# A change to a kernel

A Trainium2 kernel in raw Bass. Each change is traced through the code before it is run; then its result is given, and at the end why.

## The inputs

From the reference program:

~~~python
kernel_name = 'mk_dlrm_tower_d1_rec_r8_0ac960'
~~~

The reference program's inputs, by name, type and shape:

~~~text
dense_ctx: float32 [512, 16]
ids: int32 [512, 39]
tbl_0: float32 [125000, 16]
tbl_1: float32 [1250, 16]
tbl_2: float32 [12500, 16]
tbl_3: float32 [1000, 16]
tbl_4: float32 [1250, 16]
tbl_5: float32 [1250, 16]
tbl_6: float32 [1000, 16]
tbl_7: float32 [1000, 16]
tbl_8: float32 [12500, 16]
tbl_9: float32 [1000, 16]
tbl_10: float32 [12500, 16]
tbl_11: float32 [12500, 16]
tbl_12: float32 [125000, 16]
tbl_13: float32 [12500, 16]
tbl_14: float32 [1250, 16]
tbl_15: float32 [125000, 16]
tbl_16: float32 [12500, 16]
tbl_17: float32 [1000, 16]
tbl_18: float32 [12500, 16]
tbl_19: float32 [125000, 16]
tbl_20: float32 [1000, 16]
tbl_21: float32 [12500, 16]
tbl_22: float32 [12500, 16]
tbl_23: float32 [1250, 16]
tbl_24: float32 [125000, 16]
tbl_25: float32 [12500, 16]
tbl_26: float32 [1000, 16]
tbl_27: float32 [1000, 16]
tbl_28: float32 [12500, 16]
tbl_29: float32 [1250, 16]
tbl_30: float32 [1250, 16]
tbl_31: float32 [125000, 16]
tbl_32: float32 [1000, 16]
tbl_33: float32 [125000, 16]
tbl_34: float32 [12500, 16]
tbl_35: float32 [125000, 16]
tbl_36: float32 [1250, 16]
tbl_37: float32 [1000, 16]
tbl_38: float32 [125000, 16]
W_top1: float32 [272, 512]
b_top1: float32 [512]
W_top2: float32 [512, 256]
b_top2: float32 [256]
W_top3: float32 [256, 1]
L0_rec_w0: float32 [39, 39, 128]
L0_rec_w1: float32 [39, 64, 128]
L0_rec_w2: float32 [39, 64, 128]
L0_rec_b0: float32 [128]
L0_rec_b1: float32 [128]
L0_rec_b2: float32 [128]
~~~

## The kernel

This version passes the check below. Parts that the changes do not touch are left out, as marked.

~~~python
import concourse.bass as bass
from concourse import mybir
from contextlib import ExitStack
BATCH, FIELDS, DIM = 512, 39, 16
PART = 128
OUT = 128
KEEP = OUT // 2
SUB = 32
N = DIM * SUB
CHUNKS = BATCH // SUB
BY = PART // SUB
GATHERS = -(-FIELDS // BY)
ROT = FIELDS // 2 + 1
ROT_PER_TILE = PART // FIELDS
T0 = -(-ROT // ROT_PER_TILE)
TURN = FIELDS + 1
ROWS0 = ROT_PER_TILE * TURN
LAST0 = (ROT - (T0 - 1) * ROT_PER_TILE) * TURN
T1 = -(-FIELDS // 2)
SKEW = 11
LAST = T1 - 1
TIMES = 5
LINES = TIMES * FIELDS
GT = 2
G0 = -(-T0 // GT)
G1 = T1 // GT
SPLIT = {0: (1,), 1: (2, 4, 6, 8), 2: (2, 5, 8)}
GROUPS = {0: G0, 1: G1, 2: G1}
WHOLE_SLOTS = 4
RAW_SLOTS = 2
PART_SLOTS = 4
LAG = 2
SECTION = 4
SECTIONS = T1 // SECTION
STORES = 2 * BY
FOLDS = 3
H1, H2, DENSE = 512, 256, 16
def tiles_of(layer, g):
    return range(GT * g, min(T0 if layer == 0 else T1 - 1, GT * g + GT))
def whole_tiles(layer):
    return [t for g in range(GROUPS[layer]) if g not in SPLIT[layer] for t in tiles_of(layer, g)]
def split_tiles(layer):
    return [t for g in SPLIT[layer] for t in tiles_of(layer, g)]
def tower(nc, A, fields, out):
    fp32, fp32r, i32 = mybir.dt.float32, mybir.dt.float32r, mybir.dt.int32
    ALU, ACT = mybir.AluOpType, mybir.ActivationFunctionType
    RELU = ACT.Relu
    with ExitStack() as ctx:
        def sb(name, shape, dt=fp32):
            return ctx.enter_context(nc.sbuf_tensor(name, shape, dt))
        def bank(name):
            return ctx.enter_context(nc.psum_tensor(name, [PART, N], fp32))
        def sem(name):
            return ctx.enter_context(nc.semaphore(name))
        W = {n: len(whole_tiles(n)) for n in range(3)}
        P0, P1, P2 = (len(split_tiles(n)) for n in range(3))
        PARTS = P0 + P1 + P2 + 2
        w = [sb(f"w{n}", [PART, W[n], OUT]) for n in range(3)]
        w_high = sb("w_high", [PART, PARTS, OUT], fp32r)
        w_low = sb("w_low", [PART, PARTS, OUT], fp32r)
        wt3 = sb("wt3", [PART, H2 // PART])
        bias = sb("bias", [PART, 3])
        bt1 = sb("bt1", [PART, H1 // PART])
# ... lines 64 to 68 left out
        emb = [sb(f"emb{n}", [PART, GATHERS * DIM]) for n in range(2)]
        xt = sb("xt", [PART, 2, PART])
        rot = sb("rot", [PART, T0, N])
        rep = sb("rep", [ROWS0, N])
        bc = [sb(f"bc{n}", [PART, T1, N]) for n in range(2)]
        whole = sb("whole", [PART, WHOLE_SLOTS, GT, N])
        raw = sb("raw", [PART, RAW_SLOTS, GT, N])
        high = sb("high", [PART, PART_SLOTS, GT, N], fp32r)
        low = sb("low", [PART, PART_SLOTS, GT, N], fp32r)
        stack_raw = sb("stack_raw", [PART, N])
        stack = sb("stack", [PART, N], fp32r)
# ... lines 80 to 83 left out
        denseT = sb("denseT", [DENSE, BATCH])
        rows = bc[1][:, :, :].rearrange("p a n -> p (a n)").rearrange("p (t s) -> p t s", s=OUT)
        to_split = rows[:, 0:PARTS, :]
        w0_rev = rows[:, PARTS:PARTS + T0, :]
        wt1 = bc[0][:, 0:2, :]
        wt1_dense = bc[0][0:DENSE, 2, :]
        wt2 = bc[0][:, 3:5, :].rearrange("p a (b n) -> p (a b) n", n=H2)
# ... lines 91 to 94 left out
        xk = [bank(f"xk{n}") for n in range(2)]
        tp = bank("tp")
        top = [bank(f"top{n}") for n in range(2)]
        left0 = top[1][0:ROWS0, :]
        h1_banks = (top[0], top[1], tp, z[0])
        ids_in = sem("ids_in")
        w0_in = sem("w0_in")
# ... lines 102 to 108 left out
        w0_ready = sem("w0_ready")
        w_high_ready = sem("w_high_ready")
        w_low_ready = sem("w_low_ready")
        rows_ready = sem("rows_ready")
        gathered = [sem(f"gathered{n}") for n in range(2)]
        transposed = sem("transposed")
        xt_ready = sem("xt_ready")
        stored = sem("stored")
        rep_in = sem("rep_in")
        left_ready = sem("left_ready")
        rot_first = sem("rot_first")
        rot_rest = sem("rot_rest")
        bc_in = [[sem(f"bc_in{b}_{n}") for n in range(SECTIONS)] for b in range(2)]
        whole_ready = sem("whole_ready")
        whole_free = sem("whole_free")
        raw_ready = sem("raw_ready")
        high_ready = sem("high_ready")
        low_ready = sem("low_ready")
        parts_free = sem("parts_free")
        stack_ready = sem("stack_ready")
        stack_high = sem("stack_high")
        stack_low = sem("stack_low")
        stack_free = sem("stack_free")
# ... lines 132 to 143 left out
        written = sem("written")
        block = ctx.enter_context(nc.Block())
        CHUNK_ROWS = LINES * N
        ROWS = (ROWS0, PART, PART)
        PHASES = range(1, CHUNKS)
        IN = range(CHUNKS)
        STEPS = [(0, 0), (1, 0), (0, 1), (2, 0), (0, 2), (1, 1)]
        STEPS += [(layer, p + 2 - layer) for p in PHASES for layer in range(3) if p + 2 - layer in IN]
        EACH = [(layer, c, g) for layer, c in STEPS for g in range(GROUPS[layer])]
        WHOLE_NO = {x: n for n, x in enumerate(x for x in EACH if x[2] not in SPLIT[x[0]])}
        SPLIT_NO = {x: n for n, x in enumerate(x for x in EACH if x[2] in SPLIT[x[0]])}
        STACK_NO = {x: n for n, x in enumerate(x for x in STEPS if x[0])}
        FOLDED = [(0, 0), (1, 0), (0, 1), (0, 2), (1, 1)]
        FOLDED += [x for p in range(1, CHUNKS + 1) for x in ((2, p - 1), (0, p + 2), (1, p + 1)) if x[1] in IN]
        FOLD_NO = {x: n for n, x in enumerate(FOLDED)}
        PART_AT = {(layer, t): n for n, (layer, t) in enumerate((m, t) for m in range(3) for t in split_tiles(m))}
        WHOLE_AT = {(m, t): n for m in range(3) for n, t in enumerate(whole_tiles(m))}
        def wholes_to(layer, c, g):
            return max(WHOLE_NO[layer, c, h] for h in range(g + 1) if h not in SPLIT[layer]) + 1
        def splits_to(layer, c, g):
            return max(SPLIT_NO[layer, c, h] for h in range(g + 1) if h in SPLIT[layer]) + 1
        def layer0_read(engine, c):
            engine.wait_ge(whole_ready, wholes_to(0, c, G0 - 1))
            engine.wait_ge(raw_ready, splits_to(0, c, G0 - 1))
        def store_rows(queue, c, part):
            at, turns, again = c * CHUNK_ROWS, GATHERS * N, FIELDS * N
            first, width = (0, PART) if part == 0 else (PART // DIM, (GATHERS - PART // DIM) * DIM)
            for f in range(BY):
                if part and f == BY - 1:
                    width = (FIELDS - f * GATHERS - first) * DIM
                queue.dma_start(bass.AP(fields.tensor, at + f * turns + first * N, [[SUB, width], [again, TIMES], [1, SUB]]),
                                xt[0:width, part, None, f * SUB:(f + 1) * SUB].to_broadcast([width, TIMES, SUB])).then_inc(stored, 16)
        @block.sync
        def _(sp):
            sp.dma_start(ids_all[:, :, :], A["ids"]).then_inc(ids_in, 16)
            sp.dma_start(w[0][0:ROWS0, :, :], A["w0_whole"].rearrange("(t p) s -> p t s", p=ROWS0)).then_inc(w0_in, 16)
            sp.dma_start(to_split[0:ROWS0, 0:P0, :], A["w0_split"].rearrange("(t p) s -> p t s", p=ROWS0)).then_inc(w0_in, 16)
            sp.dma_start(w0_rev[0:ROWS0, :, :], A["w0_rev"].rearrange("(t p) s -> p t s", p=ROWS0)).then_inc(w0_in, 16)
            sp.dma_start(to_split[:, P0:PARTS, :], A["w12_split"].rearrange("(t p) s -> p t s", p=PART)).then_inc(split_in, 16)
            for layer in (1, 2):
                sp.dma_start(w[layer][:, :, :], A[f"w{layer}_whole"].rearrange("(t p) s -> p t s", p=PART)).then_inc(w12_in, 16)
# ... lines 185 to 190 left out
            def load_rotations(c):
                at = c * CHUNK_ROWS
                if c > 1:
                    sp.wait_ge(left_ready, c - 1)
                elif c:
                    layer0_read(sp, 0)
                for r in range(ROT_PER_TILE):
                    src = bass.AP(fields.tensor, at, [[N, TURN], [1, N]])
                    sp.dma_start(rep[r * TURN:(r + 1) * TURN, :], src).then_inc(rep_in, 16)
                if c > 1:
                    layer0_read(sp, c - 1)
                for first, last, arrived in ((0, GT, rot_first), (GT, T0, rot_rest)):
                    src = bass.AP(fields.tensor, at + first * ROT_PER_TILE * N, [[N, PART], [ROT_PER_TILE * N, last - first], [1, N]])
                    sp.dma_start(rot[:, first:last, :], src).then_inc(arrived, 16)
            def load_broadcasts(c, sections=range(SECTIONS)):
                at, b = c * CHUNK_ROWS, c % 2
                if c == 1:
                    sp.wait_ge(w0_ready, 2)
                    sp.wait_ge(w_high_ready, 2)
                    sp.wait_ge(w_low_ready, 2)
                for n in sections:
                    first, end = SECTION * n, min(LAST, SECTION * (n + 1))
                    if c >= 2:
                        g = (end - 1) // GT
                        sp.wait_ge(whole_ready, wholes_to(2, c - 2, g))
                        if g >= SPLIT[2][0]:
                            sp.wait_ge(raw_ready, splits_to(2, c - 2, g))
                    src = bass.AP(fields.tensor, at + (SKEW * first % FIELDS) * N, [[N, PART], [SKEW * N, end - first], [1, N]])
                    sp.dma_start(bc[b][:, first:end, :], src).then_inc(bc_in[b][n], 16)
                if SECTIONS - 1 not in sections:
                    return
                if c >= 2:
                    sp.wait_ge(stack_ready, STACK_NO[2, c - 2] + 1)
                for half in range(2):
                    src = bass.AP(fields.tensor, at + (SKEW * LAST % FIELDS) * N, [[N, KEEP], [1, N]])
                    sp.dma_start(bc[b][half * KEEP:(half + 1) * KEEP, LAST, :], src).then_inc(bc_in[b][SECTIONS - 1], 16)
# ... lines 227 to 250 left out
        def _(pool):
# ... lines 252 to 258 left out
            def gather(c):
                if c >= 2:
                    pool.wait_ge(transposed, c - 1)
                for j in range(GATHERS):
                    pool.indirect_dma_start(emb[c % 2][:, j * DIM:(j + 1) * DIM], None, A["tables"],
                                            bass.IndirectOffsetOnAxis(rows_all[:, c, j:j + 1], 0)).then_inc(gathered[c % 2], 16)
            def landed(c):
                pool.wait_ge(gathered[c % 2], (c // 2 + 1) * 16 * GATHERS)
            issued = {"folds": 0, "stacks": 0}
            def own_done():
                if issued["folds"]:
                    pool.wait_ge(folded, FOLDS * issued["folds"])
                if issued["stacks"]:
                    pool.wait_ge(stack_low, issued["stacks"])
            def stack_part(layer, c):
                own_done()
                pool.wait_ge(stack_high, STACK_NO[layer, c] + 1)
                pool.tensor_tensor(stack[KEEP:PART, :], stack_raw[KEEP:PART, :], stack[KEEP:PART, :], ALU.subtract).then_inc(stack_low, 1)
                issued["stacks"] += 1
            def fold(layer, c):
                n = FOLDS * FOLD_NO[layer, c]
                part = (slice(0, KEEP), slice(KEEP, PART), slice(0, PART))[layer]
                column = layer // 2
                src, width = direct[column], N // 2
                own_done()
                pool.wait_ge(d_ready[layer], c + 1)
                pool.tensor_tensor(halves[0][part, :], src[part, 0:width], src[part, width:2 * width], ALU.add).then_inc(d_free[layer], 1)
                pool.wait_ge(d_free[layer], c + 1)
                pool.tensor_tensor(halves[1][part, :], halves[0][part, 0:width // 2], halves[0][part, width // 2:width], ALU.add).then_inc(folded, 1)
                pool.wait_ge(folded, n + 1)
                pool.tensor_tensor(halves[2][part, :], halves[1][part, 0:width // 4], halves[1][part, width // 4:width // 2], ALU.add).then_inc(folded, 1)
                pool.wait_ge(folded, n + 2)
                pool.tensor_tensor(logits[part, column, c * SUB:(c + 1) * SUB], halves[2][part, 0:SUB], halves[2][part, SUB:2 * SUB], ALU.add).then_inc(folded, 1)
                issued["folds"] += 1
# ... lines 293 to 310 left out
            for p in range(1, CHUNKS + 1):
                if p + 4 in IN:
                    own_done()
                    gather(p + 4)
                    landed(p + 4)
                fold(2, p - 1)
                if p + 1 in IN:
                    stack_part(1, p + 1)
                if p + 2 in IN:
                    fold(0, p + 2)
# ... lines 321 to 325 left out
        def _(act):
# ... lines 327 to 334 left out
            def turned(c):
                act.wait_ge(transposed, c + 1)
                if c:
                    act.wait_ge(stored, c * 16 * STORES)
                rest = GATHERS * DIM - PART
                act.activation(xt[:, 0, :], tp[:, 0:PART], ACT.Copy).then_inc(xt_ready, 1)
                act.activation(xt[0:rest, 1, :], tp[0:rest, PART:2 * PART], ACT.Copy).then_inc(xt_ready, 1)
            def left_factor(c):
                act.wait_ge(rep_in, (c + 1) * 16 * ROT_PER_TILE)
                layer0_read(act, c - 1)
                act.activation(left0, rep[:, :], ACT.Copy).then_inc(left_ready, 1)
            def high_part(layer, c, g):
                k, m = SPLIT_NO[layer, c, g], ROWS[layer]
                act.wait_ge(raw_ready, k + 1)
                if k >= PART_SLOTS:
                    act.wait_ge(parts_free, k + 1 - PART_SLOTS)
                act.activation(high[0:m, k % PART_SLOTS], raw[0:m, k % RAW_SLOTS], ACT.Copy).then_inc(high_ready, 1)
            def stack_part(layer, c):
                n = STACK_NO[layer, c]
                act.wait_ge(stack_ready, n + 1)
                if n:
                    act.wait_ge(stack_free, n)
                act.activation(stack[:, :], stack_raw[:, :], ACT.Copy).then_inc(stack_high, 1)
            def kept(layer):
                for half in range(2):
                    act.activation(xk[layer][half * KEEP:(half + 1) * KEEP, :], z[layer][0:KEEP, :], RELU, bias=bias[0:KEEP, layer:layer + 1]).then_inc(x_ready[layer], 1)
            def layer0_out(c):
                act.wait_ge(whole_free, wholes_to(0, c, G0 - 1))
                if c:
                    act.wait_ge(d_free[0], c)
                act.activation(direct[0][0:KEEP, :], z[0][KEEP:OUT, :], RELU, bias=bias[KEEP:OUT, 0:1]).then_inc(d_ready[0], 1)
                if c:
                    act.wait_ge(stack_ready, STACK_NO[1, c - 1] + 1)
                kept(0)
            def layer1_direct(c):
                act.wait_ge(stack_free, STACK_NO[1, c] + 1)
                if c:
                    act.wait_ge(d_free[1], c)
                act.activation(direct[0][KEEP:OUT, :], z[1][KEEP:OUT, :], RELU, bias=bias[KEEP:OUT, 1:2]).then_inc(d_ready[1], 1)
            def layer1_kept(c):
                if c:
                    act.wait_ge(stack_ready, STACK_NO[2, c - 1] + 1)
                kept(1)
            def layer2_out(c):
                act.wait_ge(stack_free, STACK_NO[2, c] + 1)
                if c:
                    act.wait_ge(d_free[2], c)
                act.activation(direct[1][:, :], z[2][:, :], RELU, bias=bias[:, 2:3]).then_inc(d_ready[2], 1)
            act.wait_ge(small_in, 64)
            act.wait_ge(dense_t, 1)
            act.activation(denseT[:, :], top[0][0:DENSE, :], ACT.Copy).then_inc(dense_ready, 1)
            act.wait_ge(w0_ready, 2)
            act.activation(w_high[0:ROWS0, 0:P0, :], to_split[0:ROWS0, 0:P0, :], ACT.Copy).then_inc(w_high_ready, 1)
            act.wait_ge(split_in, 16)
            act.activation(w_high[:, P0:PARTS, :], to_split[:, P0:PARTS, :], ACT.Copy).then_inc(w_high_ready, 1)
            turned(0)
            act.wait_ge(xt_ready, 2)
            store_rows(act, 0, 1)
            turned(1)
            for g in SPLIT[0]:
                high_part(0, 0, g)
            layer0_out(0)
            for g in SPLIT[1]:
                high_part(1, 0, g)
            stack_part(1, 0)
# ... lines 400 to 402 left out
            turned(2)
            for g in SPLIT[0]:
                high_part(0, 1, g)
            layer0_out(1)
            for g in SPLIT[2]:
                high_part(2, 0, g)
            stack_part(2, 0)
            left_factor(2)
            for g in SPLIT[0]:
                high_part(0, 2, g)
            high_part(1, 1, SPLIT[1][0])
            turned(3)
            for g in SPLIT[1][1:]:
                high_part(1, 1, g)
# ... lines 417 to 421 left out
            for p in range(1, CHUNKS + 1):
                if p + 2 in IN:
                    for g in SPLIT[0]:
                        high_part(0, p + 2, g)
                layer2_out(p - 1)
                if p + 1 in IN:
                    high_part(1, p + 1, SPLIT[1][0])
                if p + 3 in IN:
                    turned(p + 3)
# ... lines 431 to 458 left out
            act.activation(y, xk[0][0:1, :], ACT.Copy).then_inc(y_ready, 1)
        @block.vector
        def _(dve):
            dve.wait_ge(w0_in, 48)
            nc.vector.tensor_tensor(w[0][0:ROWS0, :, :], w[0][0:ROWS0, :, :], w0_rev[0:ROWS0, 0:W[0], :], ALU.add).then_inc(w0_ready, 1)
            nc.vector.tensor_tensor(to_split[0:ROWS0, 0:P0, :], to_split[0:ROWS0, 0:P0, :], w0_rev[0:ROWS0, W[0]:T0, :], ALU.add).then_inc(w0_ready, 1)
            dve.wait_ge(w_high_ready, 1)
            dve.wait_ge(w0_ready, 2)
            nc.vector.tensor_tensor(w_low[0:ROWS0, 0:P0, :], to_split[0:ROWS0, 0:P0, :], w_high[0:ROWS0, 0:P0, :], ALU.subtract).then_inc(w_low_ready, 1)
            dve.wait_ge(split_in, 16)
            dve.wait_ge(w_high_ready, 2)
            nc.vector.tensor_tensor(w_low[:, P0:PARTS, :], to_split[:, P0:PARTS, :], w_high[:, P0:PARTS, :], ALU.subtract).then_inc(w_low_ready, 1)
            pending = []
            def low_part(layer, c, g):
                k, m = SPLIT_NO[layer, c, g], ROWS[layer]
                dve.wait_ge(high_ready, k + 1)
                nc.vector.tensor_tensor(low[0:m, k % PART_SLOTS], raw[0:m, k % RAW_SLOTS], high[0:m, k % PART_SLOTS], ALU.subtract).then_inc(low_ready, 1)
            def lows(age):
                for x in pending:
                    x[0] += 1
                while pending and pending[0][0] >= age:
                    low_part(*pending.pop(0)[1])
            def product(layer, c, g, left, right):
                m = ROWS[layer]
                if g in SPLIT[layer]:
                    k = SPLIT_NO[layer, c, g]
                    if k >= RAW_SLOTS:
                        dve.wait_ge(low_ready, k + 1 - RAW_SLOTS)
                    nc.vector.tensor_tensor(raw[0:m, k % RAW_SLOTS], left, right, ALU.mult).then_inc(raw_ready, 1)
                    pending.append([-1, (layer, c, g)])
                else:
                    n = WHOLE_NO[layer, c, g]
                    if n >= WHOLE_SLOTS:
                        dve.wait_ge(whole_free, n + 1 - WHOLE_SLOTS)
                    tiles = tiles_of(layer, g)
                    rows = LAST0 if layer == 0 and T0 - 1 in tiles else m
                    nc.vector.tensor_tensor(whole[0:rows, n % WHOLE_SLOTS, 0:len(tiles)], left, right, ALU.mult).then_inc(whole_ready, 1)
            def layer0(c):
                if c:
                    dve.wait_ge(left_ready, c)
                else:
                    dve.wait_ge(rep_in, 16 * ROT_PER_TILE)
                left = left0 if c else rep
                dve.wait_ge(rot_first, (c + 1) * 16)
                for g in range(G0):
                    if g == 1:
                        dve.wait_ge(rot_rest, (c + 1) * 16)
                    tiles = tiles_of(0, g)
                    m = LAST0 if T0 - 1 in tiles else ROWS0
                    product(0, c, g, rot[0:m, tiles[0]:tiles[-1] + 1, :], left[0:m, None, :].to_broadcast([m, len(tiles), N]))
                    lows(LAG)
            def fields_layer(layer, c):
                b, x = c % 2, xk[layer - 1]
                dve.wait_ge(x_ready[layer - 1], 2 * (c + 1))
                for g in range(G1):
                    if layer == 1 and g % (SECTION // GT) == 0:
                        n = g // (SECTION // GT)
                        dve.wait_ge(bc_in[b][n], (c // 2 + 1) * (16 if n < SECTIONS - 1 else 48))
                    tiles = tiles_of(layer, g)
                    product(layer, c, g, bc[b][:, tiles[0]:tiles[-1] + 1, :], x[:, None, :].to_broadcast([PART, len(tiles), N]))
                    lows(LAG)
                n = STACK_NO[layer, c]
                if n:
                    dve.wait_ge(stack_low, n)
                nc.vector.tensor_tensor(stack_raw[:, :], bc[b][:, LAST, :], x[:, :], ALU.mult).then_inc(stack_ready, 1)
                lows(LAG)
# ... lines 525 to 531 left out
        def _(pe):
            def transposes(c):
                pe.wait_ge(gathered[c % 2], (c // 2 + 1) * 16 * GATHERS)
                if c:
                    pe.wait_ge(xt_ready, 2 * c)
                nc.tensor.transpose(tp[:, 0:PART], emb[c % 2][:, 0:PART], ident[:, :])
                rest = GATHERS * DIM - PART
                nc.tensor.transpose(tp[0:rest, PART:2 * PART], emb[c % 2][:, PART:PART + rest], ident[:, :]).then_inc(transposed, 1)
            def split_group(layer, c, g):
                k, m = SPLIT_NO[layer, c, g], ROWS[layer]
                pe.wait_ge(low_ready, k + 1)
                for u, t in enumerate(tiles_of(layer, g)):
                    n, out_z = PART_AT[layer, t], z[layer][:, :]
                    nc.tensor.matmul(out_z, w_high[0:m, n, :], high[0:m, k % PART_SLOTS, u], start=False, stop=False)
                    nc.tensor.matmul(out_z, w_low[0:m, n, :], high[0:m, k % PART_SLOTS, u], start=False, stop=False)
                    ins = nc.tensor.matmul(out_z, w_high[0:m, n, :], low[0:m, k % PART_SLOTS, u], start=False, stop=False)
                ins.then_inc(parts_free, 1)
            def whole_group(layer, c, g):
                k = WHOLE_NO[layer, c, g]
                pe.wait_ge(whole_ready, k + 1)
                for u, t in enumerate(tiles_of(layer, g)):
                    m = LAST0 if layer == 0 and t == T0 - 1 else ROWS[layer]
                    ins = nc.tensor.matmul(z[layer][:, :], w[layer][0:m, WHOLE_AT[layer, t], :], whole[0:m, k % WHOLE_SLOTS, u],
                                           start=(t == 0), stop=(layer == 0 and t == T0 - 1))
                ins.then_inc(whole_free, 1)
            def stacked(layer, c):
                n = PARTS - 3 + layer
                pe.wait_ge(stack_low, STACK_NO[layer, c] + 1)
                nc.tensor.matmul(z[layer][:, :], w_high[:, n, :], stack[:, :], start=False, stop=False)
                nc.tensor.matmul(z[layer][:, :], w_low[:, n, :], stack[:, :], start=False, stop=True).then_inc(stack_free, 1)
            def one_layer(layer, c):
                if c:
                    pe.wait_ge(d_ready[layer], c)
                    if layer < 2:
                        pe.wait_ge(x_ready[layer], 2 * c)
                for g in range(GROUPS[layer]):
                    if g in SPLIT[layer]:
                        split_group(layer, c, g)
                    else:
                        whole_group(layer, c, g)
                    if (layer, c, g) == (0, 0, 0):
                        transposes(1)
                if layer:
                    stacked(layer, c)
            pe.wait_ge(ident_ready, 1)
            pe.wait_ge(small_in, 64)
            for j in range(BATCH // PART):
                ins = nc.tensor.transpose(top[0][0:DENSE, j * PART:(j + 1) * PART], dense[:, j, :], ident[:, :])
            ins.then_inc(dense_t, 1)
            transposes(0)
            pe.wait_ge(w0_ready, 2)
            pe.wait_ge(w12_in, 32)
            pe.wait_ge(w_low_ready, 2)
            for layer, c in STEPS:
                one_layer(layer, c)
                if layer and c == 0:
# ... lines 588 to 621 left out
def kernel(**inputs):
# ... lines 623 to 627 left out
    given = {k: _np.ascontiguousarray(v) for k, v in inputs.items()
             if k not in ("L0_rec_w0", "L0_rec_w1", "L0_rec_w2", "ids") and not k.startswith("tbl_")}
# ... lines 630 to 638 left out
    base[0:FIELDS] = starts[0:FIELDS]
    given["base"] = _np.repeat(base.reshape(BY, GATHERS), SUB, axis=0)
    w0 = _np.asarray(inputs["L0_rec_w0"])
    r, i = _np.arange(ROT)[:, None], _np.arange(FIELDS)[None, :]
    j = (i + r) % FIELDS
    fwd, rev = _np.zeros((2, T0 * ROT_PER_TILE, TURN, OUT), w0.dtype)
    fwd[0:ROT, 0:FIELDS] = w0[i + 0 * r, j]
    rev[1:ROT, 0:FIELDS] = w0[j, i + 0 * r][1:]
    fwd, rev = fwd.reshape(T0, ROWS0, OUT), rev.reshape(T0, ROWS0, OUT)
    given["w0_whole"] = _np.ascontiguousarray(fwd[whole_tiles(0)].reshape(-1, OUT))
    given["w0_split"] = _np.ascontiguousarray(fwd[split_tiles(0)].reshape(-1, OUT))
    given["w0_rev"] = _np.ascontiguousarray(rev[whole_tiles(0) + split_tiles(0)].reshape(-1, OUT))
    t, p = _np.arange(T1)[:, None], _np.arange(PART)[None, :]
    p = _np.where(t == LAST, p % KEEP, p)
    field, channel = (SKEW * t + p) % FIELDS, p % KEEP
# ... lines 654 to 658 left out
    for name, a in given.items():
        arrays["in_" + name] = a
        aps[name] = nc.dram_tensor("in_" + name, a.shape, _mybir.dt.from_np(a.dtype), kind="ExternalInput").ap()
    fields = nc.dram_tensor("fields", (CHUNKS * LINES * N,), _mybir.dt.float32).ap()
    out = nc.dram_tensor("out_y", (BATCH, 1), _mybir.dt.float32, kind="ExternalOutput").ap()
# ... lines 664 to 667 left out
~~~

## The check

Each version is built for the chip and then run in the instruction-level simulator with its race detector on. The run must end, and the outputs must be finite and agree with the reference within bounds. A version can fail by a data race, a semaphore race, a deadlock, NaN or inf, wrong values, a read of memory that it has not written, or a refusal by the build. The simulator fills memory that was never written with NaN and refuses most reads of bytes that still belong to an earlier tile.

## Change 1, to the kernel above

~~~diff
--- before.py
+++ after.py
@@ -10,12 +10,14 @@
 CHUNKS = BATCH // SUB
 BY = PART // SUB
 GATHERS = -(-FIELDS // BY)
-ROT = FIELDS // 2 + 1
-ROT_PER_TILE = PART // FIELDS
-T0 = -(-ROT // ROT_PER_TILE)
-TURN = FIELDS + 1
-ROWS0 = ROT_PER_TILE * TURN
-LAST0 = (ROT - (T0 - 1) * ROT_PER_TILE) * TURN
+RUNS0 = ((0, 6), (FIELDS, 10), (2 * FIELDS, 37), (3 * FIELDS, 0))
+RIGHT0 = (10, 11, 12, 13, 28, 29)
+T0 = len(RIGHT0)
+REST = ((11, 11, 17), (11, 10, 18))
+REST_ROWS = sum(length for _, _, length in REST)
+COPIES = 3
+REST_ALL = slice(0, COPIES * REST_ROWS)
+REST_LOW = slice(KEEP, KEEP + REST_ROWS)
 T1 = -(-FIELDS // 2)
 SKEW = 11
 LAST = T1 - 1
@@ -30,6 +32,8 @@
 RAW_SLOTS = 2
 PART_SLOTS = 4
 LAG = 2
+REST_BY_VECTOR = 3
+REST_AFTER = (1, 7)
 SECTION = 4
 SECTIONS = T1 // SECTION
 STORES = 2 * BY
@@ -37,6 +41,8 @@
 H1, H2, DENSE = 512, 256, 16
 def tiles_of(layer, g):
     return range(GT * g, min(T0 if layer == 0 else T1 - 1, GT * g + GT))
+def left0_field(p):
+    return (p + [distance for first, distance in RUNS0 if first <= p][-1]) % FIELDS
 def whole_tiles(layer):
     return [t for g in range(GROUPS[layer]) if g not in SPLIT[layer] for t in tiles_of(layer, g)]
 def split_tiles(layer):
@@ -56,8 +62,8 @@
         P0, P1, P2 = (len(split_tiles(n)) for n in range(3))
         PARTS = P0 + P1 + P2 + 2
         w = [sb(f"w{n}", [PART, W[n], OUT]) for n in range(3)]
-        w_high = sb("w_high", [PART, PARTS, OUT], fp32r)
-        w_low = sb("w_low", [PART, PARTS, OUT], fp32r)
+        w_high = sb("w_high", [PART, PARTS + 1, OUT], fp32r)
+        w_low = sb("w_low", [PART, PARTS + 1, OUT], fp32r)
         wt3 = sb("wt3", [PART, H2 // PART])
         bias = sb("bias", [PART, 3])
         bt1 = sb("bt1", [PART, H1 // PART])
@@ -69,7 +75,8 @@
         emb = [sb(f"emb{n}", [PART, GATHERS * DIM]) for n in range(2)]
         xt = sb("xt", [PART, 2, PART])
         rot = sb("rot", [PART, T0, N])
-        rep = sb("rep", [ROWS0, N])
+        rest = sb("rest", [COPIES * REST_ROWS, 2, N])
+        rep = sb("rep", [PART, N])
         bc = [sb(f"bc{n}", [PART, T1, N]) for n in range(2)]
         whole = sb("whole", [PART, WHOLE_SLOTS, GT, N])
         raw = sb("raw", [PART, RAW_SLOTS, GT, N])
@@ -84,7 +91,8 @@
         denseT = sb("denseT", [DENSE, BATCH])
         rows = bc[1][:, :, :].rearrange("p a n -> p (a n)").rearrange("p (t s) -> p t s", s=OUT)
         to_split = rows[:, 0:PARTS, :]
-        w0_rev = rows[:, PARTS:PARTS + T0, :]
+        w0_rev = rows[:, PARTS:PARTS + T0 + 2, :]
+        rest_w = rows[:, PARTS + T0 + 2:PARTS + T0 + 4, :]
         wt1 = bc[0][:, 0:2, :]
         wt1_dense = bc[0][0:DENSE, 2, :]
         wt2 = bc[0][:, 3:5, :].rearrange("p a (b n) -> p (a b) n", n=H2)
@@ -95,7 +103,7 @@
         xk = [bank(f"xk{n}") for n in range(2)]
         tp = bank("tp")
         top = [bank(f"top{n}") for n in range(2)]
-        left0 = top[1][0:ROWS0, :]
+        left0 = top[1][:, :]
         h1_banks = (top[0], top[1], tp, z[0])
         ids_in = sem("ids_in")
         w0_in = sem("w0_in")
@@ -109,6 +117,7 @@
         w0_ready = sem("w0_ready")
         w_high_ready = sem("w_high_ready")
         w_low_ready = sem("w_low_ready")
+        rest_w_ready = sem("rest_w_ready")
         rows_ready = sem("rows_ready")
         gathered = [sem(f"gathered{n}") for n in range(2)]
         transposed = sem("transposed")
@@ -118,6 +127,7 @@
         left_ready = sem("left_ready")
         rot_first = sem("rot_first")
         rot_rest = sem("rot_rest")
+        rest_in = sem("rest_in")
         bc_in = [[sem(f"bc_in{b}_{n}") for n in range(SECTIONS)] for b in range(2)]
         whole_ready = sem("whole_ready")
         whole_free = sem("whole_free")
@@ -144,7 +154,6 @@
         written = sem("written")
         block = ctx.enter_context(nc.Block())
         CHUNK_ROWS = LINES * N
-        ROWS = (ROWS0, PART, PART)
         PHASES = range(1, CHUNKS)
         IN = range(CHUNKS)
         STEPS = [(0, 0), (1, 0), (0, 1), (2, 0), (0, 2), (1, 1)]
@@ -152,7 +161,8 @@
         EACH = [(layer, c, g) for layer, c in STEPS for g in range(GROUPS[layer])]
         WHOLE_NO = {x: n for n, x in enumerate(x for x in EACH if x[2] not in SPLIT[x[0]])}
         SPLIT_NO = {x: n for n, x in enumerate(x for x in EACH if x[2] in SPLIT[x[0]])}
-        STACK_NO = {x: n for n, x in enumerate(x for x in STEPS if x[0])}
+        STACK_NO = {x: n for n, x in enumerate(STEPS)}
+        REST_BEHIND = {STEPS[n + 1]: x[1] for n, x in enumerate(STEPS[:-1]) if x[0] == 0 and x[1]}
         FOLDED = [(0, 0), (1, 0), (0, 1), (0, 2), (1, 1)]
         FOLDED += [x for p in range(1, CHUNKS + 1) for x in ((2, p - 1), (0, p + 2), (1, p + 1)) if x[1] in IN]
         FOLD_NO = {x: n for n, x in enumerate(FOLDED)}
@@ -165,6 +175,15 @@
         def layer0_read(engine, c):
             engine.wait_ge(whole_ready, wholes_to(0, c, G0 - 1))
             engine.wait_ge(raw_ready, splits_to(0, c, G0 - 1))
+            engine.wait_ge(stack_ready, STACK_NO[0, c] + 1)
+        def load_rest(queue, c):
+            for copy in range(COPIES):
+                row = copy * REST_ROWS
+                for field, distance, length in REST:
+                    for side, first in enumerate((field, field + distance)):
+                        src = bass.AP(fields.tensor, c * CHUNK_ROWS + first * N, [[N, length], [1, N]])
+                        queue.dma_start(rest[row:row + length, side, :], src).then_inc(rest_in, 16)
+                    row += length
         def store_rows(queue, c, part):
             at, turns, again = c * CHUNK_ROWS, GATHERS * N, FIELDS * N
             first, width = (0, PART) if part == 0 else (PART // DIM, (GATHERS - PART // DIM) * DIM)
@@ -176,9 +195,10 @@
         @block.sync
         def _(sp):
             sp.dma_start(ids_all[:, :, :], A["ids"]).then_inc(ids_in, 16)
-            sp.dma_start(w[0][0:ROWS0, :, :], A["w0_whole"].rearrange("(t p) s -> p t s", p=ROWS0)).then_inc(w0_in, 16)
-            sp.dma_start(to_split[0:ROWS0, 0:P0, :], A["w0_split"].rearrange("(t p) s -> p t s", p=ROWS0)).then_inc(w0_in, 16)
-            sp.dma_start(w0_rev[0:ROWS0, :, :], A["w0_rev"].rearrange("(t p) s -> p t s", p=ROWS0)).then_inc(w0_in, 16)
+            sp.dma_start(w[0][:, :, :], A["w0_whole"].rearrange("(t p) s -> p t s", p=PART)).then_inc(w0_in, 16)
+            sp.dma_start(to_split[:, 0:P0, :], A["w0_split"].rearrange("(t p) s -> p t s", p=PART)).then_inc(w0_in, 16)
+            sp.dma_start(rest_w, A["w0_rest"].rearrange("(t p) s -> p t s", p=PART)).then_inc(w0_in, 16)
+            sp.dma_start(w0_rev, A["w0_rev"].rearrange("(t p) s -> p t s", p=PART)).then_inc(w0_in, 16)
             sp.dma_start(to_split[:, P0:PARTS, :], A["w12_split"].rearrange("(t p) s -> p t s", p=PART)).then_inc(split_in, 16)
             for layer in (1, 2):
                 sp.dma_start(w[layer][:, :, :], A[f"w{layer}_whole"].rearrange("(t p) s -> p t s", p=PART)).then_inc(w12_in, 16)
@@ -194,20 +214,22 @@
                     sp.wait_ge(left_ready, c - 1)
                 elif c:
                     layer0_read(sp, 0)
-                for r in range(ROT_PER_TILE):
-                    src = bass.AP(fields.tensor, at, [[N, TURN], [1, N]])
-                    sp.dma_start(rep[r * TURN:(r + 1) * TURN, :], src).then_inc(rep_in, 16)
+                for (first, distance), (end, _) in zip(RUNS0, RUNS0[1:] + ((PART, 0),)):
+                    src = bass.AP(fields.tensor, at + (first + distance) % FIELDS * N, [[N, end - first], [1, N]])
+                    sp.dma_start(rep[first:end, :], src).then_inc(rep_in, 16)
                 if c > 1:
                     layer0_read(sp, c - 1)
-                for first, last, arrived in ((0, GT, rot_first), (GT, T0, rot_rest)):
-                    src = bass.AP(fields.tensor, at + first * ROT_PER_TILE * N, [[N, PART], [ROT_PER_TILE * N, last - first], [1, N]])
-                    sp.dma_start(rot[:, first:last, :], src).then_inc(arrived, 16)
+                for t in range(0, T0, GT):
+                    src = bass.AP(fields.tensor, at + RIGHT0[t] * N, [[N, PART], [(RIGHT0[t + 1] - RIGHT0[t]) * N, GT], [1, N]])
+                    sp.dma_start(rot[:, t:t + GT, :], src).then_inc(rot_rest if t else rot_first, 16)
+                if c:
+                    load_rest(sp, c)
             def load_broadcasts(c, sections=range(SECTIONS)):
                 at, b = c * CHUNK_ROWS, c % 2
                 if c == 1:
-                    sp.wait_ge(w0_ready, 2)
-                    sp.wait_ge(w_high_ready, 2)
-                    sp.wait_ge(w_low_ready, 2)
+                    sp.wait_ge(w0_ready, 3)
+                    sp.wait_ge(w_high_ready, 3)
+                    sp.wait_ge(w_low_ready, 3)
                 for n in sections:
                     first, end = SECTION * n, min(LAST, SECTION * (n + 1))
                     if c >= 2:
@@ -271,10 +293,11 @@
                 if issued["stacks"]:
                     pool.wait_ge(stack_low, issued["stacks"])
             def stack_part(layer, c):
+                n, lower = STACK_NO[layer, c], slice(KEEP, PART) if layer else REST_LOW
                 own_done()
-                pool.wait_ge(stack_high, STACK_NO[layer, c] + 1)
-                pool.tensor_tensor(stack[KEEP:PART, :], stack_raw[KEEP:PART, :], stack[KEEP:PART, :], ALU.subtract).then_inc(stack_low, 1)
-                issued["stacks"] += 1
+                pool.wait_ge(stack_high, n + 1)
+                pool.tensor_tensor(stack[lower, :], stack_raw[lower, :], stack[lower, :], ALU.subtract).then_inc(stack_low, 1)
+                issued["stacks"] = n + 1
             def fold(layer, c):
                 n = FOLDS * FOLD_NO[layer, c]
                 part = (slice(0, KEEP), slice(KEEP, PART), slice(0, PART))[layer]
@@ -314,6 +337,8 @@
                     gather(p + 4)
                     landed(p + 4)
                 fold(2, p - 1)
+                if p + 2 in IN:
+                    stack_part(0, p + 2)
                 if p + 1 in IN:
                     stack_part(1, p + 1)
                 if p + 2 in IN:
@@ -340,26 +365,26 @@
                 act.activation(xt[:, 0, :], tp[:, 0:PART], ACT.Copy).then_inc(xt_ready, 1)
                 act.activation(xt[0:rest, 1, :], tp[0:rest, PART:2 * PART], ACT.Copy).then_inc(xt_ready, 1)
             def left_factor(c):
-                act.wait_ge(rep_in, (c + 1) * 16 * ROT_PER_TILE)
+                act.wait_ge(rep_in, (c + 1) * 16 * len(RUNS0))
                 layer0_read(act, c - 1)
                 act.activation(left0, rep[:, :], ACT.Copy).then_inc(left_ready, 1)
             def high_part(layer, c, g):
-                k, m = SPLIT_NO[layer, c, g], ROWS[layer]
+                k = SPLIT_NO[layer, c, g]
                 act.wait_ge(raw_ready, k + 1)
                 if k >= PART_SLOTS:
                     act.wait_ge(parts_free, k + 1 - PART_SLOTS)
-                act.activation(high[0:m, k % PART_SLOTS], raw[0:m, k % RAW_SLOTS], ACT.Copy).then_inc(high_ready, 1)
+                act.activation(high[:, k % PART_SLOTS], raw[:, k % RAW_SLOTS], ACT.Copy).then_inc(high_ready, 1)
             def stack_part(layer, c):
-                n = STACK_NO[layer, c]
+                n, filled = STACK_NO[layer, c], slice(0, PART) if layer else REST_ALL
                 act.wait_ge(stack_ready, n + 1)
                 if n:
                     act.wait_ge(stack_free, n)
-                act.activation(stack[:, :], stack_raw[:, :], ACT.Copy).then_inc(stack_high, 1)
+                act.activation(stack[filled, :], stack_raw[filled, :], ACT.Copy).then_inc(stack_high, 1)
             def kept(layer):
                 for half in range(2):
                     act.activation(xk[layer][half * KEEP:(half + 1) * KEEP, :], z[layer][0:KEEP, :], RELU, bias=bias[0:KEEP, layer:layer + 1]).then_inc(x_ready[layer], 1)
             def layer0_out(c):
-                act.wait_ge(whole_free, wholes_to(0, c, G0 - 1))
+                act.wait_ge(stack_free, STACK_NO[0, c] + 1)
                 if c:
                     act.wait_ge(d_free[0], c)
                 act.activation(direct[0][0:KEEP, :], z[0][KEEP:OUT, :], RELU, bias=bias[KEEP:OUT, 0:1]).then_inc(d_ready[0], 1)
@@ -384,15 +409,21 @@
             act.wait_ge(dense_t, 1)
             act.activation(denseT[:, :], top[0][0:DENSE, :], ACT.Copy).then_inc(dense_ready, 1)
             act.wait_ge(w0_ready, 2)
-            act.activation(w_high[0:ROWS0, 0:P0, :], to_split[0:ROWS0, 0:P0, :], ACT.Copy).then_inc(w_high_ready, 1)
+            act.activation(w_high[:, 0:P0, :], to_split[:, 0:P0, :], ACT.Copy).then_inc(w_high_ready, 1)
+            act.wait_ge(w0_ready, 3)
+            act.activation(w_high[:, PARTS, :], rest_w[:, 0, :], ACT.Copy)
+            act.activation(w_low[:, PARTS, :], rest_w[:, 1, :], ACT.Copy).then_inc(w_high_ready, 1)
             act.wait_ge(split_in, 16)
             act.activation(w_high[:, P0:PARTS, :], to_split[:, P0:PARTS, :], ACT.Copy).then_inc(w_high_ready, 1)
             turned(0)
             act.wait_ge(xt_ready, 2)
             store_rows(act, 0, 1)
-            turned(1)
+            act.wait_ge(stored, 16 * STORES)
+            load_rest(act, 0)
             for g in SPLIT[0]:
                 high_part(0, 0, g)
+            turned(1)
+            stack_part(0, 0)
             layer0_out(0)
             for g in SPLIT[1]:
                 high_part(1, 0, g)
@@ -403,6 +434,7 @@
             turned(2)
             for g in SPLIT[0]:
                 high_part(0, 1, g)
+            stack_part(0, 1)
             layer0_out(1)
             for g in SPLIT[2]:
                 high_part(2, 0, g)
@@ -410,6 +442,7 @@
             left_factor(2)
             for g in SPLIT[0]:
                 high_part(0, 2, g)
+            stack_part(0, 2)
             high_part(1, 1, SPLIT[1][0])
             turned(3)
             for g in SPLIT[1][1:]:
@@ -424,6 +457,8 @@
                     for g in SPLIT[0]:
                         high_part(0, p + 2, g)
                 layer2_out(p - 1)
+                if p + 2 in IN:
+                    stack_part(0, p + 2)
                 if p + 1 in IN:
                     high_part(1, p + 1, SPLIT[1][0])
                 if p + 3 in IN:
@@ -459,54 +494,69 @@
             act.activation(y, xk[0][0:1, :], ACT.Copy).then_inc(y_ready, 1)
         @block.vector
         def _(dve):
-            dve.wait_ge(w0_in, 48)
-            nc.vector.tensor_tensor(w[0][0:ROWS0, :, :], w[0][0:ROWS0, :, :], w0_rev[0:ROWS0, 0:W[0], :], ALU.add).then_inc(w0_ready, 1)
-            nc.vector.tensor_tensor(to_split[0:ROWS0, 0:P0, :], to_split[0:ROWS0, 0:P0, :], w0_rev[0:ROWS0, W[0]:T0, :], ALU.add).then_inc(w0_ready, 1)
+            dve.wait_ge(w0_in, 64)
+            nc.vector.tensor_tensor(w[0][:, :, :], w[0][:, :, :], w0_rev[:, 0:W[0], :], ALU.add).then_inc(w0_ready, 1)
+            nc.vector.tensor_tensor(to_split[:, 0:P0, :], to_split[:, 0:P0, :], w0_rev[:, W[0]:T0, :], ALU.add).then_inc(w0_ready, 1)
+            nc.vector.tensor_tensor(rest_w, rest_w, w0_rev[:, T0:T0 + 2, :], ALU.add).then_inc(w0_ready, 1)
             dve.wait_ge(w_high_ready, 1)
             dve.wait_ge(w0_ready, 2)
-            nc.vector.tensor_tensor(w_low[0:ROWS0, 0:P0, :], to_split[0:ROWS0, 0:P0, :], w_high[0:ROWS0, 0:P0, :], ALU.subtract).then_inc(w_low_ready, 1)
+            nc.vector.tensor_tensor(w_low[:, 0:P0, :], to_split[:, 0:P0, :], w_high[:, 0:P0, :], ALU.subtract).then_inc(w_low_ready, 1)
+            dve.wait_ge(w_high_ready, 2)
+            dve.wait_ge(w0_ready, 3)
+            nc.vector.tensor_tensor(w_low[:, PARTS, :], rest_w[:, 1, :], w_low[:, PARTS, :], ALU.subtract).then_inc(w_low_ready, 1)
+            dve.wait_ge(w_low_ready, 2)
+            nc.vector.tensor_tensor(w_high[:, PARTS, :], w_high[:, PARTS, :], w_low[:, PARTS, :], ALU.add).then_inc(rest_w_ready, 1)
             dve.wait_ge(split_in, 16)
-            dve.wait_ge(w_high_ready, 2)
+            dve.wait_ge(w_high_ready, 3)
             nc.vector.tensor_tensor(w_low[:, P0:PARTS, :], to_split[:, P0:PARTS, :], w_high[:, P0:PARTS, :], ALU.subtract).then_inc(w_low_ready, 1)
             pending = []
             def low_part(layer, c, g):
-                k, m = SPLIT_NO[layer, c, g], ROWS[layer]
+                k = SPLIT_NO[layer, c, g]
                 dve.wait_ge(high_ready, k + 1)
-                nc.vector.tensor_tensor(low[0:m, k % PART_SLOTS], raw[0:m, k % RAW_SLOTS], high[0:m, k % PART_SLOTS], ALU.subtract).then_inc(low_ready, 1)
+                nc.vector.tensor_tensor(low[:, k % PART_SLOTS], raw[:, k % RAW_SLOTS], high[:, k % PART_SLOTS], ALU.subtract).then_inc(low_ready, 1)
             def lows(age):
                 for x in pending:
                     x[0] += 1
                 while pending and pending[0][0] >= age:
                     low_part(*pending.pop(0)[1])
             def product(layer, c, g, left, right):
-                m = ROWS[layer]
                 if g in SPLIT[layer]:
                     k = SPLIT_NO[layer, c, g]
                     if k >= RAW_SLOTS:
                         dve.wait_ge(low_ready, k + 1 - RAW_SLOTS)
-                    nc.vector.tensor_tensor(raw[0:m, k % RAW_SLOTS], left, right, ALU.mult).then_inc(raw_ready, 1)
+                    nc.vector.tensor_tensor(raw[:, k % RAW_SLOTS], left, right, ALU.mult).then_inc(raw_ready, 1)
                     pending.append([-1, (layer, c, g)])
                 else:
                     n = WHOLE_NO[layer, c, g]
                     if n >= WHOLE_SLOTS:
                         dve.wait_ge(whole_free, n + 1 - WHOLE_SLOTS)
                     tiles = tiles_of(layer, g)
-                    rows = LAST0 if layer == 0 and T0 - 1 in tiles else m
-                    nc.vector.tensor_tensor(whole[0:rows, n % WHOLE_SLOTS, 0:len(tiles)], left, right, ALU.mult).then_inc(whole_ready, 1)
+                    nc.vector.tensor_tensor(whole[:, n % WHOLE_SLOTS, 0:len(tiles)], left, right, ALU.mult).then_inc(whole_ready, 1)
             def layer0(c):
                 if c:
                     dve.wait_ge(left_ready, c)
                 else:
-                    dve.wait_ge(rep_in, 16 * ROT_PER_TILE)
+                    dve.wait_ge(rep_in, 16 * len(RUNS0))
                 left = left0 if c else rep
                 dve.wait_ge(rot_first, (c + 1) * 16)
                 for g in range(G0):
                     if g == 1:
-                        dve.wait_ge(rot_rest, (c + 1) * 16)
+                        dve.wait_ge(rot_rest, (c + 1) * 16 * (G0 - 1))
                     tiles = tiles_of(0, g)
-                    m = LAST0 if T0 - 1 in tiles else ROWS0
-                    product(0, c, g, rot[0:m, tiles[0]:tiles[-1] + 1, :], left[0:m, None, :].to_broadcast([m, len(tiles), N]))
+                    product(0, c, g, rot[:, tiles[0]:tiles[-1] + 1, :], left[:, None, :].to_broadcast([PART, len(tiles), N]))
                     lows(LAG)
+                n = STACK_NO[0, c]
+                if n:
+                    dve.wait_ge(stack_low, n)
+                dve.wait_ge(rest_in, (c + 1) * 16 * COPIES * len(REST) * 2)
+                nc.vector.tensor_tensor(stack_raw[REST_ALL, :], rest[:, 0, :], rest[:, 1, :], ALU.mult).then_inc(stack_ready, 1)
+                lows(LAG)
+                if c == 0:
+                    rest_low(0)
+            def rest_low(c):
+                n = STACK_NO[0, c]
+                dve.wait_ge(stack_high, n + 1)
+                nc.vector.tensor_tensor(stack[REST_LOW, :], stack_raw[REST_LOW, :], stack[REST_LOW, :], ALU.subtract).then_inc(stack_low, 1)
             def fields_layer(layer, c):
                 b, x = c % 2, xk[layer - 1]
                 dve.wait_ge(x_ready[layer - 1], 2 * (c + 1))
@@ -517,6 +567,8 @@
                     tiles = tiles_of(layer, g)
                     product(layer, c, g, bc[b][:, tiles[0]:tiles[-1] + 1, :], x[:, None, :].to_broadcast([PART, len(tiles), N]))
                     lows(LAG)
+                    if g == 0 and (layer, c) in REST_BEHIND and REST_BEHIND[layer, c] < REST_BY_VECTOR:
+                        rest_low(REST_BEHIND[layer, c])
                 n = STACK_NO[layer, c]
                 if n:
                     dve.wait_ge(stack_low, n)
@@ -538,27 +590,29 @@
                 rest = GATHERS * DIM - PART
                 nc.tensor.transpose(tp[0:rest, PART:2 * PART], emb[c % 2][:, PART:PART + rest], ident[:, :]).then_inc(transposed, 1)
             def split_group(layer, c, g):
-                k, m = SPLIT_NO[layer, c, g], ROWS[layer]
+                k = SPLIT_NO[layer, c, g]
                 pe.wait_ge(low_ready, k + 1)
                 for u, t in enumerate(tiles_of(layer, g)):
                     n, out_z = PART_AT[layer, t], z[layer][:, :]
-                    nc.tensor.matmul(out_z, w_high[0:m, n, :], high[0:m, k % PART_SLOTS, u], start=False, stop=False)
-                    nc.tensor.matmul(out_z, w_low[0:m, n, :], high[0:m, k % PART_SLOTS, u], start=False, stop=False)
-                    ins = nc.tensor.matmul(out_z, w_high[0:m, n, :], low[0:m, k % PART_SLOTS, u], start=False, stop=False)
+                    nc.tensor.matmul(out_z, w_high[:, n, :], high[:, k % PART_SLOTS, u], start=False, stop=False)
+                    nc.tensor.matmul(out_z, w_low[:, n, :], high[:, k % PART_SLOTS, u], start=False, stop=False)
+                    ins = nc.tensor.matmul(out_z, w_high[:, n, :], low[:, k % PART_SLOTS, u], start=False, stop=False)
                 ins.then_inc(parts_free, 1)
             def whole_group(layer, c, g):
                 k = WHOLE_NO[layer, c, g]
                 pe.wait_ge(whole_ready, k + 1)
                 for u, t in enumerate(tiles_of(layer, g)):
-                    m = LAST0 if layer == 0 and t == T0 - 1 else ROWS[layer]
-                    ins = nc.tensor.matmul(z[layer][:, :], w[layer][0:m, WHOLE_AT[layer, t], :], whole[0:m, k % WHOLE_SLOTS, u],
-                                           start=(t == 0), stop=(layer == 0 and t == T0 - 1))
+                    ins = nc.tensor.matmul(z[layer][:, :], w[layer][:, WHOLE_AT[layer, t], :], whole[:, k % WHOLE_SLOTS, u],
+                                           start=(t == 0), stop=False)
                 ins.then_inc(whole_free, 1)
             def stacked(layer, c):
                 n = PARTS - 3 + layer
                 pe.wait_ge(stack_low, STACK_NO[layer, c] + 1)
                 nc.tensor.matmul(z[layer][:, :], w_high[:, n, :], stack[:, :], start=False, stop=False)
                 nc.tensor.matmul(z[layer][:, :], w_low[:, n, :], stack[:, :], start=False, stop=True).then_inc(stack_free, 1)
+            def rest_of(c):
+                pe.wait_ge(stack_low, STACK_NO[0, c] + 1)
+                nc.tensor.matmul(z[0][:, :], w_high[REST_ALL, PARTS, :], stack[REST_ALL, :], start=False, stop=True).then_inc(stack_free, 1)
             def one_layer(layer, c):
                 if c:
                     pe.wait_ge(d_ready[layer], c)
@@ -571,8 +625,14 @@
                         whole_group(layer, c, g)
                     if (layer, c, g) == (0, 0, 0):
                         transposes(1)
+                    if (layer, c) in REST_BEHIND:
+                        other = REST_BEHIND[layer, c]
+                        if g == REST_AFTER[other >= REST_BY_VECTOR]:
+                            rest_of(other)
                 if layer:
                     stacked(layer, c)
+                elif c == 0:
+                    rest_of(0)
             pe.wait_ge(ident_ready, 1)
             pe.wait_ge(small_in, 64)
             for j in range(BATCH // PART):
@@ -581,7 +641,8 @@
             transposes(0)
             pe.wait_ge(w0_ready, 2)
             pe.wait_ge(w12_in, 32)
-            pe.wait_ge(w_low_ready, 2)
+            pe.wait_ge(w_low_ready, 3)
+            pe.wait_ge(rest_w_ready, 1)
             for layer, c in STEPS:
                 one_layer(layer, c)
                 if layer and c == 0:
@@ -639,15 +700,31 @@
     base[0:FIELDS] = starts[0:FIELDS]
     given["base"] = _np.repeat(base.reshape(BY, GATHERS), SUB, axis=0)
     w0 = _np.asarray(inputs["L0_rec_w0"])
-    r, i = _np.arange(ROT)[:, None], _np.arange(FIELDS)[None, :]
-    j = (i + r) % FIELDS
-    fwd, rev = _np.zeros((2, T0 * ROT_PER_TILE, TURN, OUT), w0.dtype)
-    fwd[0:ROT, 0:FIELDS] = w0[i + 0 * r, j]
-    rev[1:ROT, 0:FIELDS] = w0[j, i + 0 * r][1:]
-    fwd, rev = fwd.reshape(T0, ROWS0, OUT), rev.reshape(T0, ROWS0, OUT)
+    fwd, rev = _np.zeros((2, T0, PART, OUT), w0.dtype)
+    rest_fwd, rest_rev = _np.zeros((2, 2, PART, OUT), w0.dtype)
+    met = set()
+    def place(i, j, to_fwd, to_rev, at):
+        to_fwd[at] = w0[i, j]
+        if i != j:
+            to_rev[at] = w0[j, i]
+        met.add((min(i, j), max(i, j)))
+    for t in range(T0):
+        for p in range(PART):
+            i, j = left0_field(p), (p + RIGHT0[t]) % FIELDS
+            if (min(i, j), max(i, j)) not in met:
+                place(i, j, fwd, rev, (t, p))
+    for copy in range(COPIES):
+        row = copy * REST_ROWS
+        for first, distance, length in REST:
+            for i in range(first, first + length):
+                low = copy and not REST_LOW.start <= row < REST_LOW.stop
+                place(i, i + distance, rest_fwd, rest_rev, (int(low), row))
+                row += 1
+    assert len(met) == FIELDS * (FIELDS + 1) // 2
     given["w0_whole"] = _np.ascontiguousarray(fwd[whole_tiles(0)].reshape(-1, OUT))
     given["w0_split"] = _np.ascontiguousarray(fwd[split_tiles(0)].reshape(-1, OUT))
-    given["w0_rev"] = _np.ascontiguousarray(rev[whole_tiles(0) + split_tiles(0)].reshape(-1, OUT))
+    given["w0_rest"] = rest_fwd.reshape(-1, OUT)
+    given["w0_rev"] = _np.concatenate([rev[whole_tiles(0) + split_tiles(0)], rest_rev]).reshape(-1, OUT)
     t, p = _np.arange(T1)[:, None], _np.arange(PART)[None, :]
     p = _np.where(t == LAST, p % KEEP, p)
     field, channel = (SKEW * t + p) % FIELDS, p % KEEP
~~~

### Trace

1. Diff order.
 - Constants: 3 runs of 39 partitions plus 11, `T0` 6, `G0` 3, `REST` 35 rows in 3 copies, `REST_ALL` 0:105, `REST_LOW` 64:99.
 - Buffers: `w_high`/`w_low` one slot more, new `rest`, `rep` and `left0` at 128 rows, `w0_rev` 8 slots, `rest_w` 2 slots. Semaphores `rest_w_ready`, `rest_in`.
 - `STACK_NO` now numbers every step; `REST_BEHIND` is new; `layer0_read` also waits `stack_ready`.
 - sync: weight, `rep`, `rot` and `rest` loads, wait values 3. pool: `stack_part` for layer 0.
 - act: the rest weights, `load_rest(act, 0)`, `turned(1)` moved, `stack_part(0, c)`, `layer0_out` on `stack_free`.
 - vector: weight preparation, full-height products, rest product, `rest_low`. PE: `rest_of`. Host: `place`.

2. Is every field pair met exactly once? `met` is not tested in the REST loop, so an overlap would double a term. Right minus left is RIGHT0 minus run distance. Run 6 gives 4,5,6,7,22,23, cyclic 4-7,17,16. Run 10 gives 0-3,18,19. Run 37 (that is -2) gives 12-15,30,31, cyclic 12-15,9,8. Distances 10 and 11 remain. Partitions 117..127 hold i=0..10: RIGHT 10 and 11 give starts 0..10; 28 gives distance 11 from starts 28..38; 29 gives distance 10 from starts 29..38, and (0,10) again, skipped by `met`. Missing are distance 11 starts 11..27 (17) and distance 10 starts 11..28 (18). That is exactly REST; 745 + 35 = 780, the asserted number.

3. Do the loads match? `rep` runs start at fields 6, 49%39=10, 115%39=37 and 117%39=0, equal to `left0_field`. The last `rot` row is 29+127=156, below 195. `rep_in` gains 64 per chunk, `rot_first` 16, `rot_rest` 32 = 16*(G0-1). `rest_in` gains 3*2*2*16=192, which is the waited `16 * COPIES * len(REST) * 2`. Rows advance 17 then 18 in both loader and host.

4. Does `REST_LOW` straddling two copies spoil the split? Rows 64..69 are copy 1 items 29..34 and rows 70..98 copy 2 items 0..28: all 35 once, with high weights and low products. Rows 35..63 (items 0..28) and 99..104 (items 29..34) have low weights and high products. Copy 0 is high times high. All three terms are present.

5. Weights: `rest_w[:, 0]` is zero on the low rows and `rest_w[:, 1]` on the others. `w_low[PARTS]` becomes the residue, then is added into `w_high[PARTS]`; each row has one nonzero operand. Waits: `w_high_ready` 2, `w0_ready` 3, then own `w_low_ready` 2. Act's first rest copy has no increment; ScalarE is a strict FIFO and the second copy's completion increment follows it, by the Trainium skill's queue statement in its PSUM page. PE waits `w_low_ready` 3 and `rest_w_ready` 1. Slot PARTS=18 lies outside `P0:PARTS`, so the later split copies leave it alone.

6. `rows` has 80 slots, used to 18+6+4=28. `load_broadcasts(1)` overwrites bc[1] only after w0, high and low reach 3, which cover every reader. `w0_rev` on the host is 4+2+2 tiles, as sliced.

7. Stack chain, first numbers: (0,0)=0,(1,0)=1,(0,1)=2,(2,0)=3,(0,2)=4,(1,1)=5,(0,3)=6,(1,2)=7,(2,1)=8. Raw n waits `stack_low` n; Act waits `stack_ready` n+1 and `stack_free` n; the low waits `stack_high` n+1; PE waits `stack_low` n+1. Increments from vector (c<3) and pool (c>=3, layers 1, 2) are serialised by this chain. Pool's `issued["stacks"] = n + 1` therefore waits for its own last one.

8. Chunk 0: Act waits `stored` 128, the 8 stores of chunk 0, and loads `rest`. Can chunk 1 stores fill that count? They need `turned(1)`, which is later on Act. DVE then makes raw 0, low_part of g1 (needs `high_part(0, 0, 1)`, before `turned(1)`), and `rest_low(0)`. `turned(1)` needs PE `transposes(1)` after group 0, with `xt_ready` 2 available. `rest_of(0)` gives `stack_free` 1, then `layer0_out(0)` runs. No cycle.

9. Chunk 1: Act blocks in `layer0_out(1)` on `stack_free` 3. PE issues `rest_of(1)` after g1 of (2,0), groups 0 and 1 both whole. DVE does `rest_low(1)` after g0, needing `stack_high` 3, earlier on Act. The `kept(1)` that feeds (2,0) sits in left-out Act lines. Group 2's high part follows `layer0_out(1)`, which only needs g1. It closes. Chunk 2 rides in (1,1) likewise: `high_part(1, 1, 2)` follows `stack_part(0, 2)`.

10. Phase p=1: PE does `rest_of(3)` after g7 of (1,2). Needed: splits 2,4,6 of that layer. Could `layer0_out(3)` stand on Act before `high_part(1, 2, 6)`? Those lines are left out. However `kept(0)` inside it waits for `stack_ready` of (1,2), and DVE only reaches that product after low g6 at g8 or g9; so the passing order already has high g2, g4, g6 ahead. The high part of group 8 is not needed before g7. Pool: `fold(2, 0)` needs `layer2_out(0)`, before `stack_part(0, 3)` on Act. Raw 7 waits `stack_low` 7, from pool. Last: for (0,15), PE does `rest_of(15)` after g7 of (1,14).

11. Reuse: `rest` is rewritten after `layer0_read(sp, c - 1)`, which includes the rest product. `rep` at c=1 likewise; afterwards `left_ready`. z[0] restarts after `d_ready[0]` and `x_ready[0]`, both behind `stack_free`. `rest_of` writes z[0] while another z accumulates; z's allocation is left out, but the printed banks and three z banks make eight. `start` occurs at t=0 only, so the late matmul adds.

12. Legality: vector and pool rest inputs both start at partition 64; Act and PE use 0:105, all written. Rows 105..127 are not read for layer 0.

13. Space: growth is 4096-2048-512+1024=2560 bytes. Printed buffers total about 197,900 of about 212,800; direct, halves, logits, ids and others are left out, so the total cannot be formed. Some risk remains.

14. No fault was found. The riskiest access is `stack` shared by three steps and two low writers; `act.wait_ge(stack_free, n)` with `dve.wait_ge(stack_low, n)` closes it. Remaining doubt is space and the left-out Act order. The forecast is a pass.

Verdict before the run: it passes the check (chance of passing: 84 in 100).

### Result

The version passed the check. It also gave the right result on a Trainium2 chip.

## Why change 1 passed

A near version read memory that it had not written, or went out of bounds:

~~~text
RuntimeError: Attempt to read data for sbuf tensor rest (id: 23) accessed memory that's partially uninitialized
~~~

From that version to this one:

~~~diff
--- before.py
+++ after.py
@@ -17,4 +17,5 @@
 REST_ROWS = sum(length for _, _, length in REST)
 COPIES = 3
+REST_ALL = slice(0, COPIES * REST_ROWS)
 REST_LOW = slice(KEEP, KEEP + REST_ROWS)
 T1 = -(-FIELDS // 2)
@@ -75,5 +76,5 @@
         xt = sb("xt", [PART, 2, PART])
         rot = sb("rot", [PART, T0, N])
-        rest = sb("rest", [PART, 2, N])
+        rest = sb("rest", [COPIES * REST_ROWS, 2, N])
         rep = sb("rep", [PART, N])
         bc = [sb(f"bc{n}", [PART, T1, N]) for n in range(2)]
@@ -375,9 +376,9 @@
                 act.activation(high[:, k % PART_SLOTS], raw[:, k % RAW_SLOTS], ACT.Copy).then_inc(high_ready, 1)
             def stack_part(layer, c):
-                n = STACK_NO[layer, c]
+                n, filled = STACK_NO[layer, c], slice(0, PART) if layer else REST_ALL
                 act.wait_ge(stack_ready, n + 1)
                 if n:
                     act.wait_ge(stack_free, n)
-                act.activation(stack[:, :], stack_raw[:, :], ACT.Copy).then_inc(stack_high, 1)
+                act.activation(stack[filled, :], stack_raw[filled, :], ACT.Copy).then_inc(stack_high, 1)
             def kept(layer):
                 for half in range(2):
@@ -549,5 +550,5 @@
                     dve.wait_ge(stack_low, n)
                 dve.wait_ge(rest_in, (c + 1) * 16 * COPIES * len(REST) * 2)
-                nc.vector.tensor_tensor(stack_raw[:, :], rest[:, 0, :], rest[:, 1, :], ALU.mult).then_inc(stack_ready, 1)
+                nc.vector.tensor_tensor(stack_raw[REST_ALL, :], rest[:, 0, :], rest[:, 1, :], ALU.mult).then_inc(stack_ready, 1)
                 lows(LAG)
                 if c == 0:
@@ -612,5 +613,5 @@
             def rest_of(c):
                 pe.wait_ge(stack_low, STACK_NO[0, c] + 1)
-                nc.tensor.matmul(z[0][:, :], w_high[:, PARTS, :], stack[:, :], start=False, stop=True).then_inc(stack_free, 1)
+                nc.tensor.matmul(z[0][:, :], w_high[REST_ALL, PARTS, :], stack[REST_ALL, :], start=False, stop=True).then_inc(stack_free, 1)
             def one_layer(layer, c):
                 if c:
~~~

The easiest place to break was the new `rest` tile, which holds fewer rows than the 128 partitions used elsewhere. `load_rest` writes `COPIES * REST_ROWS` rows: 3 copies of 17 + 18 = 35, so rows 0 to 104. The line that keeps it right is `stack_raw[REST_ALL, :], rest[:, 0, :], rest[:, 1, :]`, with `rest` declared `[COPIES * REST_ROWS, 2, N]`.

The near version declared `rest` as `[PART, 2, N]` and multiplied all 128 rows. Rows 105 to 127 had no writer. The message names `rest` and "partially uninitialized" memory. The only printed read of `rest` is the vector product, so that is the likely reader.

Zero weights in `w_high[:, PARTS, :]` beyond row 104 would not excuse the read. The checker refuses it first, and unwritten bytes are NaN, which a zero weight does not cancel. The same bound is carried on through the ScalarE copy into `stack[filled, :]` and the matmul over `stack[REST_ALL, :]`. At chunk 0 the rows above 104 of `stack_raw` and `stack` are unwritten too, so each reader needs the bound (each alone: not run). The rule comes from the message and the stated check.

The trace in hindsight. The forecast was right. Step 12 decided it: 0:105, "all written", with rows 105..127 not read for layer 0. It gave this one line and did not name it as the riskiest access; step 14 chose the sharing of `stack` instead.

Step 13 is false: "Printed buffers total about 197,900". With `denseT` (2,048 bytes per partition), which is printed, they come to 199,972; the growth of 2560 bytes is right.

Steps 9, 10 and 13 leaned on left-out lines: ScalarE's order around `kept(1)` and `high_part(1, 2, 6)`, and the unprinted buffers. The pass settles both doubts: no deadlock and enough space.

To carry over. When a change adds a tile filled by several DMAs, sum the rows they write and compare the sum with the partition range of every later read, including the copies and the matmul downstream. Zero weights on the remaining rows do not make reading them safe.
